# A change to a kernel

A Trainium2 kernel in Tile for eight cores. Each change is traced through the code before it is run; then its result is given, and at the end why.

## The inputs

From the reference program:

~~~python
kernel_name = 'mk_flamingo_gated_d1_seqx_r8_0db9f5'
~~~

The reference program's inputs, by name, type and shape, before any split over the cores:

~~~text
x: bfloat16 [32, 64, 512]
ctx_4096: bfloat16 [32, 64, 512]
g_xattn: bfloat16 [1]
g_ffn: bfloat16 [1]
L0_xattn_Wq: bfloat16 [512, 4096]
L0_xattn_Wk: bfloat16 [512, 512]
L0_xattn_Wv: bfloat16 [512, 512]
L0_xattn_Wo: bfloat16 [4096, 512]
L0_ffn_router_w: bfloat16 [512, 16]
L0_ffn_router_b: bfloat16 [16]
L0_ffn_router_bias: bfloat16 [16]
L0_ffn_ew1: bfloat16 [16, 512, 128]
L0_ffn_eb1: bfloat16 [16, 128]
L0_ffn_ew2: bfloat16 [16, 512, 128]
L0_ffn_eb2: bfloat16 [16, 128]
L0_ffn_ew3: bfloat16 [16, 128, 512]
L0_ffn_eb3: bfloat16 [16, 512]
L0_ffn_sw1: bfloat16 [512, 256]
L0_ffn_sb1: bfloat16 [256]
L0_ffn_sw2: bfloat16 [512, 256]
L0_ffn_sb2: bfloat16 [256]
L0_ffn_sw3: bfloat16 [256, 512]
L0_ffn_sb3: bfloat16 [512]
~~~

## The kernel

This version passes the check below.

~~~python
import math
from concourse import bass, mybir
from concourse.libnrt import (
    PhysicalAddress,
    get_dma_mask_from_physical,
    logical_to_physical_core_id,
)
from concourse.masks import make_identity
BF = mybir.dt.bfloat16
F32 = mybir.dt.float32
ALU = mybir.AluOpType
ACT = mybir.ActivationFunctionType
AX = mybir.AxisListType
D = 512
KT = 4
NB = 4
NG = 4
NH = 8
E = 16
EPS = 1e-5
SCALE = 1.0 / math.sqrt(128.0)
def input_shard_spec():
    ax = ("core_a", "core_b", "hbm")
    return {"x": (ax, None, None), "ctx_4096": (ax, None, None)}
def kernel(tc, ins, outs):
    nc = tc.nc
    ins = {n: v[tuple(slice(None) for _ in v.shape)] for n, v in ins.items()}
    x, ctx = ins["x"], ins["ctx_4096"]
    out = outs[0][:, :, :]
    xf = x.rearrange("(i b) s d -> i (b s) d", i=2)
    cf = ctx.rearrange("(i b) s d -> i (b s) d", i=2)
    outf = out.rearrange("(r i b) s d -> r i (b s) d", r=8, i=2)
    import contextlib
    with contextlib.ExitStack() as st:
        cp = st.enter_context(tc.sbuf_pool(name="const", bufs=1))
        wp = st.enter_context(tc.sbuf_pool(name="work", bufs=3))
        ps = st.enter_context(tc.psum_pool(name="ps", bufs=1))
        st.enter_context(tc.manual_schedule(engines={mybir.EngineType.SP}))
        nc.scalar.preload_act_table_set("exp_and_others")
        ident = cp.tile([128, 128], BF, name="ident")
        make_identity(nc, ident[:])
        mhalf = cp.tile([128, 2], F32, name="mhalf")
        nc.vector.memset(mhalf[:], -0.5)
        warm = cp.tile([128, D], BF, name="warm", tag="warm")
        nc.vector.memset(warm[:], 0.0)
        wps = ps.tile([128, D], F32, name="wps", tag="S", bufs=2)
        for _ in range(88):
            nc.tensor.matmul(wps[:, 0:64], warm[:, 0:128], warm[:, 0:64], start=True, stop=True)
        x_sb = cp.tile([128, 2, D], BF, name="x_sb")
        c_sb = cp.tile([128, 2, D], BF, name="c_sb")
        nc.sync.dma_start(out=x_sb[:, 0, :], in_=xf[0])
        nc.scalar.dma_start(out=x_sb[:, 1, :], in_=xf[1])
        nc.sync.dma_start(out=c_sb[:, 0, :], in_=cf[0])
        nc.scalar.dma_start(out=c_sb[:, 1, :], in_=cf[1])
        wk = cp.tile([128, KT, D], BF, name="wk", tag="wk")
        wv = cp.tile([128, KT, D], BF, name="wv")
        wq_d = ins["L0_xattn_Wq"].rearrange("(p k) n -> p k n", k=KT)
        wo_d = ins["L0_xattn_Wo"].rearrange("(g h p) n -> g p h n", g=NG, p=128)
        wqp = [cp.tile([128, 2, KT, NH * 128], BF, name=f"wq{j}", tag=f"wq{j}") for j in range(2)]
        wq = [wqp[g // 2][:, g % 2] for g in range(NG)]
        wo = [cp.tile([128, NH, D], BF, name=f"wo{g}", tag=f"wo{g}") for g in range(NG)]
        def load_q(g):
            nc.sync.dma_start(out=wq[g], in_=wq_d[:, :, g * 1024:(g + 1) * 1024])
        def load_o(g):
            nc.sync.dma_start(out=wo[g][:], in_=wo_d[g])
        nc.sync.dma_start(out=wk[:], in_=ins["L0_xattn_Wk"].rearrange("(p k) n -> p k n", k=KT))
        for z in range(2):
            nc.sync.dma_start(out=wq[0][:, :, z * 512:(z + 1) * 512], in_=wq_d[:, :, z * 512:(z + 1) * 512])
        nc.sync.dma_start(out=wv[:], in_=ins["L0_xattn_Wv"].rearrange("(p k) n -> p k n", k=KT))
        load_q(1)
        brow = cp.tile([128, 2, 128], BF, name="brow")
        nc.gpsimd.memset(brow[:], 0.0)
        nc.sync.dma_start(out=brow[0:16, 0, :], in_=ins["L0_ffn_eb1"])
        nc.sync.dma_start(out=brow[0:16, 1, :], in_=ins["L0_ffn_eb2"])
        srow = cp.tile([128, 2, 256], BF, name="srow")
        nc.gpsimd.memset(srow[:], 0.0)
        nc.sync.dma_start(out=srow[0:1, 0, :], in_=ins["L0_ffn_sb1"].unsqueeze(0))
        nc.sync.dma_start(out=srow[0:1, 1, :], in_=ins["L0_ffn_sb2"].unsqueeze(0))
        b3 = cp.tile([128, D], BF, name="b3")
        nc.gpsimd.memset(b3[:], 0.0)
        nc.sync.dma_start(out=b3[0:16, :], in_=ins["L0_ffn_eb3"])
        nc.sync.dma_start(out=b3[16:17, :], in_=ins["L0_ffn_sb3"].unsqueeze(0))
        rw = cp.tile([128, KT, E], BF, name="rw")
        nc.sync.dma_start(out=rw[:], in_=ins["L0_ffn_router_w"].rearrange("(p k) n -> p k n", k=KT))
        rbb = cp.tile([128, 2, E], BF, name="rbb")
        nc.gpsimd.memset(rbb[:], 0.0)
        nc.sync.dma_start(out=rbb[0:1, 0, :], in_=ins["L0_ffn_router_b"].unsqueeze(0))
        nc.sync.dma_start(out=rbb[:, 1, :], in_=ins["L0_ffn_router_bias"].partition_broadcast(128))
        gg = cp.tile([128, 2], BF, name="gg")
        nc.sync.dma_start(out=gg[:, 0:1], in_=ins["g_xattn"].partition_broadcast(128))
        nc.sync.dma_start(out=gg[:, 1:2], in_=ins["g_ffn"].partition_broadcast(128))
        for g in range(2, NG):
            load_q(g)
        for g in range(NG):
            load_o(g)
        sw1 = cp.tile([128, KT, 256], BF, name="sw1")
        sw2 = cp.tile([128, KT, 256], BF, name="sw2")
        sw3 = cp.tile([128, 2, D], BF, name="sw3")
        nc.sync.dma_start(out=sw1[:], in_=ins["L0_ffn_sw1"].rearrange("(p k) n -> p k n", k=KT))
        nc.sync.dma_start(out=sw2[:], in_=ins["L0_ffn_sw2"].rearrange("(p k) n -> p k n", k=KT))
        nc.sync.dma_start(out=sw3[:], in_=ins["L0_ffn_sw3"].rearrange("(a p) n -> p a n", p=128))
        ew = cp.tile([128, E, 3 * KT, 128], BF, name="ew")
        for q in range(4):
            es = slice(4 * q, 4 * q + 4)
            nc.sync.dma_start(out=ew[:, es, 0:KT, :], in_=ins["L0_ffn_ew1"][es].rearrange("e (p k) n -> p e k n", k=KT))
            nc.sync.dma_start(out=ew[:, es, KT:2 * KT, :], in_=ins["L0_ffn_ew2"][es].rearrange("e (p k) n -> p e k n", k=KT))
            nc.sync.dma_start(out=ew[:, es, 2 * KT:, :], in_=ins["L0_ffn_ew3"][es].rearrange("e p (k n) -> p e k n", k=KT))
        ewf = ew[:].rearrange("p e k n -> p (e k n)")
        NS, NX = 6, 2
        loop = [None]
        def sl_of(n):
            return bass.ds(loop[0], 1) if n == "i" else slice(n, n + 1)
        def ln_stats(srcs, tag):
            n = len(srcs)
            mv = wp.tile([128, n, 2], F32, name=f"mv{tag}")
            for i, s in enumerate(srcs):
                stt = wp.tile([128, 6], F32, name=f"bst{tag}{i}", tag="bst")
                nc.vector.bn_stats(out=stt[:], in_=s)
                nc.vector.bn_aggr(out=mv[:, i, :], in_=stt[:])
            return mv
        def ln_rstd(mv, n, tag):
            rs = wp.tile([128, n], F32, name=f"rs{tag}")
            nc.gpsimd.tensor_scalar_add(rs[:], mv[:, :, 1], EPS)
            nc.gpsimd.tensor_tensor(out=rs[:], in0=rs[:], in1=mhalf[:, 0:n], op=ALU.pow)
            return rs
        def ln_apply(src, dst, mv, rs, i):
            nc.vector.tensor_scalar(out=dst, in0=src, scalar1=mv[:, i, 0:1], scalar2=rs[:, i:i + 1], op0=ALU.subtract, op1=ALU.mult)
        hsT_all = cp.tile([128, KT, NB, 2, 64], BF, name="hsT_all")
        hsT = [hsT_all[:, :, :, z, :] for z in range(2)]
        def transpose_rows(src):
            pt = ps.tile([128, KT, 128], BF, name="pt", tag="T", bufs=2)
            sv = src.rearrange("p (c k) -> p k c", k=KT)
            for k in range(KT):
                nc.tensor.transpose(pt[:, k, :], sv[:, k, :], ident[:])
            return pt
        mvx = ln_stats([x_sb[:, i, :] for i in range(2)], "a")
        rsx = None
        for i in range(2):
            pt = transpose_rows(c_sb[:, i, :])
            (nc.scalar.copy if i == 0 else nc.vector.tensor_copy)(
                hsT[0][:, :, 2 * i:2 * i + 2], pt[:].rearrange("p k (b s) -> p k b s", b=2))
            if i == 0:
                rsx = ln_rstd(mvx, 2, "a")
        xns = []
        for i in range(2):
            xn = wp.tile([128, D], BF, name=f"xn{i}", tag="xn", bufs=2)
            ln_apply(x_sb[:, i, :], xn[:], mvx, rsx, i)
            xns.append(xn)
        for i in range(2):
            pt = transpose_rows(xns[i][:])
            (nc.vector.tensor_copy if i == 0 else nc.scalar.copy)(
                hsT[1][:, :, 2 * i:2 * i + 2], pt[:].rearrange("p k (b s) -> p k b s", b=2))
        kT = [cp.tile([128, NB, 128], BF, name=f"kT{g}") for g in range(NG)]
        vv = [cp.tile([128, D], BF, name=f"vv{b}") for b in range(NB)]
        qT = [[cp.tile([128, 2, NH, 64], BF, name=f"qT{g}_{t}", tag=f"qT{0 if (g, t) == (3, 0) else g}_{t}") for t in range(2)] for g in range(NG)]
        oT = [[cp.tile([128, NH, 128], BF, name=f"oT{g}_{t}") for t in range(2)] for g in range(NG)]
        def k_proj(g, part):
            pk = ps.tile([128, NB, 64], F32, name="pk", tag="Q", bufs=2)
            for k in range(KT):
                nc.tensor.matmul(pk[:], wk[:, k, g * 128:(g + 1) * 128], hsT[part][:, k], start=k == 0, stop=k == KT - 1)
            dst = kT[g][:, :, part * 64:part * 64 + 64]
            if g % 2 == 0:
                nc.vector.tensor_scalar_mul(dst, pk[:], SCALE)
            else:
                nc.scalar.activation(dst, pk[:], ACT.Copy, scale=SCALE)
        def v_proj(b):
            pk = ps.tile([128, D], F32, name="pk", tag="Q", bufs=2)
            for k in range(KT):
                nc.tensor.matmul(pk[:], hsT_all[:, k, b].rearrange("p z s -> p (z s)"), wv[:, k, :], start=k == 0, stop=k == KT - 1)
            nc.vector.tensor_copy(vv[b][:], pk[:])
        def q_proj(g, hp, on_dve=None, t=None):
            bs = slice(0, NB) if t is None else slice(2 * t, 2 * t + 2)
            nb = bs.stop - bs.start
            pq = ps.tile([128, 2, nb, 64], F32, name="pq", tag="Q", bufs=2)
            for hh in range(2):
                h = 2 * hp + hh
                for k in range(KT):
                    nc.tensor.matmul(pq[:, hh], wq[g][:, k, h * 128:(h + 1) * 128], hsT[1][:, k, bs], start=k == 0, stop=k == KT - 1)
            for z in ((0, 1) if t is None else (t,)):
                dst = qT[g][z][:, :, 2 * hp:2 * hp + 2, :].rearrange("p b h s -> p h b s")
                src = pq[:, :, 2 * z:2 * z + 2, :] if t is None else pq[:]
                (nc.vector.tensor_copy if (on_dve if on_dve is not None else z) else nc.scalar.copy)(dst, src)
        po = [ps.tile([128, D], F32, name=f"po{i}", tag="P", bufs=2) for i in range(2)]
        def o_proj(g, t, half):
            for h in range(4 * half, 4 * half + 4):
                nc.tensor.matmul(po[t][:], oT[g][t][:, h, :], wo[g][:, h, :], start=g == 0 and h == 0, stop=g == 3 and h == 7)
        def s_stage(g, b):
            s_ps = ps.tile([128, 4, 128], F32, name="s_ps", tag="S", bufs=2)
            for j in range(4):
                nc.tensor.matmul(s_ps[:, j, :], qT[g][b // 2][:, b % 2, 2 * j:2 * j + 2, :].rearrange("p h s -> p (h s)"), kT[g][:, b, :], start=True, stop=True)
            nm = wp.tile([128, 4], F32, name="nm", tag="nm")
            nc.vector.tensor_reduce(out=nm[:], in_=s_ps[:], axis=AX.X, op=ALU.max, negate=True)
            p_sb = wp.tile([128, 4, 128], BF, name="p_sb", tag="p_sb")
            sm = wp.tile([128, 4], F32, name="sm", tag="sm")
            for j in range(4):
                nc.scalar.activation(p_sb[:, j, :], s_ps[:, j, :], ACT.Exp, bias=nm[:, j:j + 1], scale=1.0, accum_out=sm[:, j:j + 1])
            return p_sb, sm
        def norm_stage(p_sb, sm):
            ri = wp.tile([128, 4], F32, name="ri", tag="ri")
            nc.vector.reciprocal(ri[:], sm[:])
            pn = wp.tile([128, 4, 128], BF, name="pn", tag="pn", bufs=3)
            nc.gpsimd.tensor_mul(pn[:], p_sb[:], ri[:].unsqueeze(2).to_broadcast([128, 4, 128]))
            return pn
        def t_stage(pn):
            t_ps = ps.tile([128, 4, 128], BF, name="t_ps", tag="T", bufs=2)
            for j in range(4):
                nc.tensor.transpose(t_ps[:, j, :], pn[:, j, :], ident[:])
            pT = wp.tile([128, 4, 128], BF, name="pT", tag="pT", bufs=2)
            nc.vector.tensor_copy(pT[:], t_ps[:])
            return pT
        def av_stage(g, b, pT, on_act=False, tag="T"):
            o_ps = ps.tile([128, NH, 64], F32, name="o_ps", tag=tag, bufs=2)
            nc.tensor.matmul(o_ps[:].rearrange("p h s -> p (h s)"), vv[b][:, g * 128:(g + 1) * 128], pT[:].rearrange("p j c -> p (j c)"), start=True, stop=True)
            (nc.scalar.copy if on_act else nc.vector.tensor_copy)(oT[g][b // 2][:, :, b % 2 * 64:b % 2 * 64 + 64], o_ps[:])
        x1 = cp.tile([128, 2, D], F32, name="x1")
        xT = cp.tile([128, 2, KT, 128], BF, name="xT")
        gT = cp.tile([128, 2, 128], BF, name="gT")
        tg = cp.tile([128, 2], F32, name="tg")
        tie_i = cp.tile([128, E], mybir.dt.int32, name="tie_i")
        rbias = cp.tile([128, E], F32, name="rbias")
        g8 = cp.tile([128, 2, 8], F32, name="g8")
        gate = cp.tile([128, 2, E + 1], BF, name="gate")
        tie_f = cp.tile([128, E], F32, name="tie_f")
        keyc = cp.tile([128, E], F32, name="keyc")
        kp = cp.tile([128, 1], F32, name="kp")
        kp_i = cp.tile([128, 1], mybir.dt.int32, name="kp_i")
        ones = cp.tile([128, 128], BF, name="ones")
        mask = cp.tile([128, 2, E], BF, name="mask")
        key = cp.tile([128, 2, 2, E], F32, name="key")
        k16 = cp.tile([128, 2, E], F32, name="k16")
        offs = cp.tile([128, 2, 32], mybir.dt.int32, name="offs")
        hot = cp.tile([128, 2, E], BF, name="hot")
        def gates():
            nc.gpsimd.iota(tie_i[:], pattern=[[1, E]], base=0, channel_multiplier=0)
            nc.vector.tensor_copy(tie_f[:], tie_i[:])
            nc.vector.tensor_scalar_add(keyc[:], tie_f[:], 1.0)
            nc.gpsimd.iota(kp_i[:], pattern=[[1, 1]], base=1, channel_multiplier=1)
            nc.vector.memset(kp[:], -1.0)
            nc.vector.tensor_copy(kp[0:16, :], kp_i[0:16, :])
            nc.gpsimd.memset(gT[:], 0.0)
            nc.gpsimd.memset(ones[:], 1.0)
            nc.scalar.activation(tg[:], gg[:], ACT.Exp, scale=2.0)
            nc.vector.tensor_scalar_add(tg[:], tg[:], 1.0)
            nc.vector.reciprocal(tg[:], tg[:])
            nc.vector.tensor_scalar(out=tg[:], in0=tg[:], scalar1=-2.0, scalar2=1.0, op0=ALU.mult, op1=ALU.add)
            nc.vector.scalar_tensor_tensor(out=rbias[:], in0=tie_f[:], scalar=-5e-7, in1=rbb[:, 1, :], op0=ALU.mult, op1=ALU.add)
            nc.vector.memset(g8[:], -1e30)
            nc.vector.memset(gate[:], 1.0)
        def chain(t, hold=(0, 0)):
            nc.vector.scalar_tensor_tensor(out=x1[:, t, :], in0=po[t][:], scalar=tg[:, 0:1], in1=x_sb[:, t, :], op0=ALU.mult, op1=ALU.add)
            yield
            mv = ln_stats([x1[:, t, :]], f"b{t}")
            yield
            rs = ln_rstd(mv, 1, f"b{t}")
            yield
            xn = wp.tile([128, D], BF, name=f"xm{t}", tag="xn", bufs=2)
            ln_apply(x1[:, t, :], xn[:], mv, rs, 0)
            yield
            for _ in range(hold[0]):
                yield
            pt = transpose_rows(xn[:])
            nc.vector.tensor_copy(xT[:, t], pt[:])
            yield
            lg_ps = ps.tile([128, E], F32, name="lg_ps", tag="T", bufs=2)
            for k in range(KT):
                nc.tensor.matmul(lg_ps[:], xT[:, t, k, :], rw[:, k, :], start=k == 0, stop=False)
            nc.tensor.matmul(lg_ps[:], ones[:], rbb[:, 0, :], start=False, stop=True)
            yield
            nlm = wp.tile([128, 1], F32, name="nlm", tag="nlm")
            nc.vector.tensor_reduce(out=nlm[:], in_=lg_ps[:], axis=AX.X, op=ALU.max, negate=True)
            pe_ = wp.tile([128, E], F32, name="pe_", tag="pe_")
            pse = wp.tile([128, 1], F32, name="pse", tag="pse")
            nc.scalar.activation(pe_[:], lg_ps[:], ACT.Exp, bias=nlm[:], scale=1.0, accum_out=pse[:])
            yield
            pri = wp.tile([128, 1], F32, name="pri", tag="pri")
            nc.vector.reciprocal(pri[:], pse[:])
            yield
            sc = wp.tile([128, E], F32, name="sc", tag="sc")
            nc.vector.scalar_tensor_tensor(out=sc[:], in0=pe_[:], scalar=pri[:], in1=rbias[:], op0=ALU.mult, op1=ALU.add)
            yield
            nc.vector.tensor_reduce(out=g8[:, t, 0:4], in_=sc[:].rearrange("p (a b) -> p a b", b=4), axis=AX.X, op=ALU.max)
            yield
            gs8 = wp.tile([128, 8], F32, name="gs8", tag="gs8")
            nc.vector.max(out=gs8[:], in_=g8[:, t, :])
            yield
            msk = wp.tile([128, 4], F32, name="msk", tag="msk")
            nc.vector.tensor_scalar(out=msk[:], in0=g8[:, t, 0:4], scalar1=gs8[:, 1:2], scalar2=1.0, op0=ALU.is_ge, op1=ALU.subtract)
            yield
            mg = wp.tile([128, E], F32, name="mg", tag="mg")
            nc.vector.scalar_tensor_tensor(
                out=mg[:].rearrange("p (a b) -> p a b", b=4),
                in0=msk[:].unsqueeze(2).to_broadcast([128, 4, 4]), scalar=1e30,
                in1=sc[:].rearrange("p (a b) -> p a b", b=4), op0=ALU.mult, op1=ALU.add)
            yield
            ms8 = wp.tile([128, 8], F32, name="ms8", tag="ms8")
            nc.vector.max(out=ms8[:], in_=mg[:])
            yield
            nc.vector.tensor_scalar(out=mask[:, t, :], in0=mg[:], scalar1=ms8[:, 1:2], scalar2=None, op0=ALU.is_ge)
            yield
            for _ in range(hold[1]):
                yield
            cnt = ps.tile([128, E], F32, name="cnt", tag="QT"[t], bufs=2)
            nc.tensor.matmul(cnt[:], ones[:], mask[:, t, :], start=True, stop=True)
            nc.vector.scalar_tensor_tensor(out=gate[:, t, 0:E], in0=mg[:], scalar=ms8[:, 1:2], in1=sc[:], op0=ALU.is_ge, op1=ALU.mult)
            yield
            nc.vector.scalar_tensor_tensor(out=key[:, t, 0, :], in0=cnt[:], scalar=0.5, in1=keyc[:], op0=ALU.is_ge, op1=ALU.mult)
            yield
            nc.vector.max(out=k16[:, t, 0:8], in_=key[:, t, 0, :])
            yield
            nc.vector.tensor_scalar(out=offs[:, t, 1:9], in0=k16[:, t, 0:8], scalar1=1.0, scalar2=1536.0, op0=ALU.max, op1=ALU.mult)
            if t == 1:
                nc.vector.tensor_tensor(out=offs[:, 1, 0:1], in0=k16[:, 0, NS:NS + 1], in1=k16[:, 1, NS:NS + 1], op=ALU.max)
            yield
            gate_T(t)
            nc.vector.tensor_scalar(out=hot[:, t, 0:8], in0=k16[:, t, 0:8], scalar1=kp[:], scalar2=None, op0=ALU.is_equal)
            nc.vector.tensor_copy(offs[:, t, 21:22], k16[:, t, NS:NS + 1])
            yield
        def more_slots(t):
            nc.vector.scalar_tensor_tensor(out=key[:, t, 1, :], in0=key[:, t, 0, :], scalar=k16[:, t, 7:8], in1=key[:, t, 0, :], op0=ALU.is_lt, op1=ALU.mult)
            nc.vector.max(out=k16[:, t, 8:16], in_=key[:, t, 1, :])
            nc.vector.tensor_scalar(out=offs[:, t, 9:1 + E], in0=k16[:, t, 8:16], scalar1=1.0, scalar2=1536.0, op0=ALU.max, op1=ALU.mult)
            nc.vector.tensor_copy(offs[:, t, 20:21], k16[:, t, NS + NX:NS + NX + 1])
            nc.vector.tensor_scalar(out=hot[:, t, 8:16], in0=k16[:, t, 8:16], scalar1=kp[:], scalar2=None, op0=ALU.is_equal)
        def gate_T(t):
            gT_ps = ps.tile([17, 128], BF, name="gT_ps", tag="QT"[t], bufs=2)
            nc.tensor.transpose(gT_ps[:], gate[:, t, :], ident[:])
            nc.vector.tensor_copy(gT[0:17, t, :], gT_ps[:])
        nh, htag = [0], ["hh"]
        def block(t, w1, w2, bias, gate_s, w3):
            nh[0] += 1
            hp = ps.tile([128, 2, 128], F32, name="hp", tag="Q" if nh[0] <= 2 else "QT"[nh[0] // 2 % 2], bufs=2)
            for j, w in ((1, w2), (0, w1)):
                for k in range(KT):
                    nc.tensor.matmul(hp[:, j, :], w(k), xT[:, t, k, :], start=k == 0, stop=k == KT - 1)
            g2 = wp.tile([128, 128], BF, name="g2", tag="g2", bufs=4)
            nc.scalar.activation(g2[:], hp[:, 1, :], ACT.Identity, bias=bias[2], scale=0.5 if gate_s is None else 1.0)
            th = wp.tile([128, 128], F32, name="th", tag="th", bufs=4)
            nc.scalar.activation(th[:], hp[:, 0, :], ACT.Tanh, bias=bias[0], scale=0.5)
            yield
            if gate_s is not None:
                h2 = g2
                g2 = wp.tile([128, 128], BF, name="g3", tag="g3", bufs=2)
                nc.vector.tensor_mul(g2[:], h2[:], gate_s)
                yield
            sl = wp.tile([128, 128], F32, name="sl", tag="sl", bufs=2)
            nc.vector.scalar_tensor_tensor(out=sl[:], in0=hp[:, 0, :], scalar=bias[1], in1=g2[:], op0=ALU.add, op1=ALU.mult)
            yield
            hh = wp.tile([128, 128], BF, name="hh", tag="hs" if gate_s is None else htag[0], bufs=4 if htag[0] == "hh" and gate_s is not None else 2)
            nc.vector.scalar_tensor_tensor(out=hh[:], in0=th[:], scalar=1.0, in1=sl[:], op0=ALU.add, op1=ALU.mult)
            yield (hh, w3)
        def shared_block(t, a):
            cs = slice(a * 128, a * 128 + 128)
            return block(t, lambda k: sw1[:, k, cs], lambda k: sw2[:, k, cs], [scol[:, j, a:a + 1] for j in range(3)], None, sw3[:, a, :])
        o1 = [{}, {}]
        def slot_block(t, n, gate_s, bc, z):
            o = o1[t][n] - 1536
            return block(
                t,
                lambda k: ewf[:, bass.ds(o + k * 128, 128)],
                lambda k: ewf[:, bass.ds(o + (KT + k) * 128, 128)],
                [bc[:, j, z:z + 1] for j in range(3)], gate_s, ewf[:, bass.ds(o + 2 * KT * 128, 512)])
        y = [None, None]
        def down(t, h, w3, first=False):
            nc.tensor.matmul(y[t][:], h, w3, start=first, stop=False)
        gsb = cp.tile([128, 2, NS, 128], BF, name="gsb", tag="wk")
        def gate_bc(t, ns, dst):
            gp = ps.tile([128, len(ns), 128], F32, name="gp", tag="S", bufs=2)
            for z, n in enumerate(ns):
                nc.tensor.matmul(gp[:, z, :], hot[:, t, sl_of(n)].to_broadcast([128, 128]), gT[:, t, :], start=True, stop=True)
            nc.scalar.activation(dst, gp[:], ACT.Copy, scale=0.5)
        bcol = [cp.tile([128, 3, NS], F32, name=f"bcol{t}") for t in range(2)]
        scol = cp.tile([128, 3, 2], F32, name="scol")
        def bias_cols(t, sl, n, dst):
            bp = ps.tile([128, 2, n], F32, name="bp", tag="S", bufs=2)
            for j in range(2):
                nc.tensor.matmul(bp[:, j, :], brow[:, j, :], hot[:, t, sl], start=True, stop=True)
            nc.scalar.activation(dst[:, 0, :], bp[:, 0, :], ACT.Copy, scale=0.5)
            nc.vector.tensor_copy(dst[:, 1:3, :], bp[:])
        def shared_cols():
            bp = ps.tile([128, 2, 2], F32, name="bp", tag="S", bufs=2)
            for j in range(2):
                for a in range(2):
                    nc.tensor.matmul(bp[:, j, a:a + 1], srow[:, j, a * 128:a * 128 + 128], ident[:, 0:1], start=True, stop=True)
            nc.scalar.activation(scol[:, 0, :], bp[:, 0, :], ACT.Copy, scale=0.5)
            nc.scalar.activation(scol[:, 2, :], bp[:, 1, :], ACT.Copy, scale=0.5)
            nc.vector.tensor_copy(scol[:, 1, :], bp[:, 0, :])
        def gates_bc(t):
            bias_cols(t, slice(0, NS), NS, bcol[t])
            for i in range(0, NS, 3):
                gate_bc(t, list(range(i, i + 3)), gsb[:, t, i:i + 3, :])
        why = "offsets are built from expert indices 0..15"
        PE_ = [mybir.EngineType.PE]
        def slot_regs(t, n0, n):
            _, v = nc.values_load_multi_w_load_instructions(
                offs[0:1, t, 1 + n0:1 + n0 + n], engines=PE_, min_val=1536, max_val=16 * 1536, skip_runtime_bounds_check_because=why)
            o1[t].update(zip(range(n0, n0 + n), v))
        def one_slot(t, n, gate_s, bc, z):
            htag[0] = "hx"
            *_, (h, w3) = slot_block(t, n, gate_s, bc, z)
            htag[0] = "hh"
            nc.tensor.matmul(y[t][:], h[:], w3, start=False, stop=True)
        def overflow_tile(t):
            more_slots(t)
            gx = wp.tile([128, NX, 128], BF, name="gx", tag="gx", bufs=1)
            bx = wp.tile([128, 3, NX], F32, name="bx", tag="bx", bufs=1)
            ns = list(range(NS, NS + NX))
            slot_regs(t, NS, NX)
            gate_bc(t, ns, gx[:])
            bias_cols(t, slice(NS, NS + NX), NX, bx)
            for z, n in enumerate(ns):
                one_slot(t, n, gx[:, z, :], bx, z)
            more = nc.values_load(offs[0:1, t, 20:21], min_val=0, max_val=16, skip_runtime_bounds_check_because=why)
            with tc.If(more > 0):
                with tc.For_i(NS + NX, E, 1) as i:
                    _, (o,) = nc.values_load_multi_w_load_instructions(
                        offs[0:1, t, bass.ds(i + 1, 1)], engines=PE_, min_val=1536, max_val=16 * 1536,
                        skip_runtime_bounds_check_because=why)
                    o1[t]["i"] = o
                    loop[0] = i
                    gs = wp.tile([128, 1, 128], BF, name="gs", tag="gs", bufs=1)
                    gate_bc(t, ["i"], gs[:])
                    bi = wp.tile([128, 3, 1], F32, name="bi", tag="bi", bufs=1)
                    bias_cols(t, bass.ds(i, 1), 1, bi)
                    one_slot(t, "i", gs[:, 0, :], bi, 0)
        def overflow():
            _, v = nc.values_load_multi_w_load_instructions(
                offs[0:1, 1, 0:1 + NS], min_val=0, max_val=16 * 1536, skip_runtime_bounds_check_because=why)
            o1[1] = dict(enumerate(nc.s_assert_within(r, min_val=1536, max_val=16 * 1536, skip_runtime_bounds_check_because=why) for r in v[1:]))
            with tc.If(v[0] > 0):
                for t in range(2):
                    live = nc.values_load(offs[0:1, t, 21:22], min_val=0, max_val=16, skip_runtime_bounds_check_because=why)
                    with tc.If(live > 0):
                        overflow_tile(t)
        res = [cp.tile([128, D], BF, name=f"res{t}", tag=("warm", "res1")[t]) for t in range(2)]
        rv = [cp.tile([128, 8, w], BF, name=f"rv{z}", tag=g) for z, (w, g) in enumerate(((D, "wq0"), (D // 2, "wq1"), (D // 2, "wo0")))]
        ccs = []
        def bias3(t, start=False):
            nc.tensor.matmul(y[t][:], gT[:, t, :], b3[:], start=start, stop=False)
        ready, n_down = [[], []], [0, 0]
        def down(t, final=False):
            h, w3 = ready[t].pop(0)
            nc.tensor.matmul(y[t][:], h[:], w3, start=n_down[t] == 0, stop=final)
            n_down[t] += 1
        def blk(t, b):
            g = b()
            next(g)
            if ready[t]:
                down(t)
            for r in g:
                if r is not None:
                    ready[t].append(r)
        def run(t, blocks, between, lag, last=False, drain=True, tail=()):
            cur = None
            def steps(g, n):
                for j, r in enumerate(g):
                    between(n, j)
                    if r is not None:
                        ready[t].append(r)
            for n, b in enumerate(blocks):
                g = b()
                next(g)
                while len(ready[t]) > lag:
                    down(t)
                if cur is not None:
                    steps(*cur)
                cur = (g, n)
            for f in tail:
                f()
            steps(*cur)
            while ready[t] and drain:
                down(t, last and len(ready[t]) == 1)
        def open_y(t):
            y[t] = ps.tile([128, D], F32, name=f"y{t}", tag="P", bufs=2)
        def finish_res(t):
            for hs in halves[t]:
                nc.vector.scalar_tensor_tensor(out=res[t][:, hs], in0=y[t][:, hs], scalar=tg[:, 1:2], in1=x1[:, t, hs], op0=ALU.mult, op1=ALU.add)
            nc.sync.dma_start(out=outf[0, t], in_=res[t][:])
        halves = [[slice(0, D)], [slice(0, D // 2), slice(D // 2, D)]]
        def send(t):
            if t == 0:
                ccs.append(st.enter_context(tc.collective(
                    replica_groups=[list(range(8))], shared_outs=[r[:] for r in rv], sems=3)))
            cc = ccs[0]
            for arm in tc.SwitchCoreId([mybir.EngineType.Pool, mybir.EngineType.SP]):
                rank = arm.logical % 8
                if rank == 0 and t == 0:
                    cc.wait_entry_barrier(synchronizes=[r[:] for r in rv])
                if rank != 0:
                    src = arm.pa.phys
                    dst = logical_to_physical_core_id(arm.logical - rank, arm.node_id_4, trn_type="TRN2")
                    mask = get_dma_mask_from_physical(src, dst)
                    pa = PhysicalAddress.from_phys(dst)
                    es = [e for e in range(16) if mask >> e & 1][:8]
                    m = sum(1 << e for e in es)
                for z, hs in enumerate(halves[t]):
                    sem, dstt = cc.sems[t + z], rv[t + z]
                    if rank == 0:
                        cc.wait_inc(sem, 7 * 8, acquire=[dstt[:]])
                        nc.sync.dma_start(out=outf[1:8, t].rearrange("r p d -> p r d")[:, :, hs], in_=dstt[:, 1:8, :])
                    else:
                        cc.remote_dma(dstt[:, rank, :], res[t][:, hs], remote_sem=sem, pid=pa.pnc, routing_id=pa.rid, dma_engine_mask=m)
        def O(g, t):
            return [lambda h=h: o_proj(g, t, h) for h in range(2)]
        def Q(g, ps_, t=None):
            return [lambda p=p: q_proj(g, p, t=t) for p in ps_]
        def V(*bs):
            return [lambda b=b: v_proj(b) for b in bs]
        units = [(g, 2 * t + b) for t in range(2) for g in range(NG) for b in range(2)]
        npump = [(0, 0)] * 10 + [(0, 2), (1, 0), (1, 1), (2, 3), (3, 4), (4, 0)]
        SH0 = [lambda a=a: blk(0, lambda: shared_block(0, a)) for a in range(2)]
        SL0 = [lambda n=n: blk(0, lambda: slot_block(0, n, gsb[:, 0, n, :], bcol[0], n)) for n in range(NS)]
        fills = [
            (Q(1, (1, 2)), V(0)), (Q(1, (3,)), Q(2, (0,)) + V(1)),
            (Q(2, (1,)), Q(2, (2,))), (Q(2, (3,)), Q(3, (0, 1), 0)),
            (Q(3, (2, 3), 0), O(0, 0)[:1]), ([], O(0, 0)[1:]),
            ([], O(1, 0)), (V(2), []),
            ([], O(2, 0)), (V(3), []),
            ([], O(3, 0)), (Q(3, (0, 1), 1), []),
            (Q(3, (2, 3), 1), O(0, 1)[:1]), ([], O(0, 1)[1:]),
            ([], O(1, 1)[:1] + SH0[:1]), ([], O(1, 1)[1:]),
        ]
        for part in range(2):
            for g in range(NG):
                k_proj(g, part)
        for hp in range(4):
            q_proj(0, hp, hp % 2 == 1)
        q_proj(1, 0)
        pns = {}
        side = chain(0)
        for u, (g, b) in enumerate(units):
            pre, post = fills[u]
            def pump(n):
                for _ in range(n):
                    next(side, None)
            if u == 13:
                open_y(0)
            if u >= 2 and not pre:
                pT = t_stage(pns[u - 2])
            sp = s_stage(g, b)
            for f in pre:
                f()
            if u >= 2 and pre:
                pT = t_stage(pns[u - 2])
            pump(npump[u][0])
            for f in post:
                f()
            if u >= 2:
                av_stage(*units[u - 2], pT, on_act=u >= 8 and (u % 2 == 0 or u >= 14), tag="TQ"[u >= 14])
            pns[u] = norm_stage(*sp)
            pump(npump[u][1])
            if u == 8:
                gates()
                shared_cols()
        ET = mybir.EngineType
        with tc.manual_schedule(engines={ET.PE, ET.Activation, ET.DVE}):
            w2, w3 = O(2, 1), O(3, 1)
            pT = t_stage(pns[14])
            SH0[1]()
            av_stage(*units[14], pT, on_act=True, tag="Q")
            pT = t_stage(pns[15])
            w2[0]()
            for _ in side:
                pass
            av_stage(*units[15], pT, tag="Q")
            w2[1]()
            for f in w3:
                f()
            slot_regs(0, 0, NS)
            gates_bc(0)
            bias3(0)
            c1 = chain(1)
            def pump(k):
                for _ in range(k):
                    next(c1, None)
            pump(3)
            open_y(1)
            plan = [[0, 0, 1], [0, 0, 1], [1, 1, 1], [2, 2, 2], [1, 1, 2], [1, 0, 0]]
            gens = []
            def start_shared():
                bias3(1, start=True)
                n_down[1] = 1
                for a in range(2):
                    gens.append(shared_block(1, a))
                    next(gens[-1])
                while ready[0]:
                    down(0)
            run(0, [lambda n=n: slot_block(0, n, gsb[:, 0, n, :], bcol[0], n) for n in range(NS)],
                lambda n, j: pump(plan[n][j]), 1, drain=False, tail=[start_shared])
            for g in gens:
                for r in g:
                    if r is not None:
                        ready[1].append(r)
                pump(3)
            for _ in c1:
                pass
        overflow()
        with tc.manual_schedule(engines={ET.PE, ET.Activation, ET.DVE}):
            down(0, True)
            gates_bc(1)
            finish_res(0)
            bias3(1)
        send(0)
        with tc.manual_schedule(engines={ET.PE, ET.Activation, ET.DVE}):
            run(1, [lambda n=n: slot_block(1, n, gsb[:, 1, n, :], bcol[1], n) for n in range(NS)],
                lambda n, j: None, 1, last=True)
            finish_res(1)
        send(1)
~~~

## The check

Each version is built for the chip and then run in the instruction-level simulator with its race detector on. The run must end, and the outputs must be finite and agree with the reference within bounds. A version can fail by a data race, a semaphore race, a deadlock, NaN or inf, wrong values, a read of memory that it has not written, or a refusal by the build. The simulator fills memory that was never written with NaN and refuses most reads of bytes that still belong to an earlier tile. Tile gives a tile its slot at its first write; tiles of one tag take their slots in the order in which the code first writes them, while other ready work may be reordered; a deadlock over slots is found when the kernel is built.

## Change 1, to the kernel above

~~~diff
--- before.py
+++ after.py
@@ -106,7 +106,7 @@
             nc.sync.dma_start(out=ew[:, es, KT:2 * KT, :], in_=ins["L0_ffn_ew2"][es].rearrange("e (p k) n -> p e k n", k=KT))
             nc.sync.dma_start(out=ew[:, es, 2 * KT:, :], in_=ins["L0_ffn_ew3"][es].rearrange("e p (k n) -> p e k n", k=KT))
         ewf = ew[:].rearrange("p e k n -> p (e k n)")
-        NS, NX = 6, 2
+        NS, NX = 3, 2
         loop = [None]
         def sl_of(n):
             return bass.ds(loop[0], 1) if n == "i" else slice(n, n + 1)
~~~

### Trace

1. The diff has one hunk: `NS, NX = 6, 2` becomes `NS, NX = 3, 2`. It touches the shapes of `gsb` (tag `wk`) and `bcol`, the `offs` and `k16` columns, the `gates_bc` trips, the register counts, the block lists of both `run` calls, and the overflow range. Through `nh` it also changes which PSUM tag (`Q` or `T`) each later `hp` gets.

2. Shapes. `gsb` becomes 2·3·128·2 = 1536 bytes in tag `wk`, whose other tile holds 4·512·2 = 4096 bytes. `bcol` shrinks to 3·3 floats. `range(0, NS, 3)` makes one trip, filling `gsb` 0..2. All three indices used by `slot_block` are written. Closed.

3. Does the overflow path still cover every expert? Main slots are 0..2, the `NX` slots are 3 and 4, and `tc.For_i(NS + NX, E, 1)` covers 5..15. The test `k16[:, t, NS:NS + 1]` reads column 3, which `nc.vector.max(out=k16[:, t, 0:8]` writes. The `more` test reads column 5, from the same write. `offs` columns 1..3 feed `slot_regs(0, 0, NS)`. More work goes into overflow, with the same sums. Closed by these indices.

4. Does `plan`, with six rows, break on three blocks? `between(n, j)` uses rows 0..2, so there is no index error. The open question is what `chain(1)` has reached when `start_shared` reads `xT[:, 1]`. `pump(3)` reaches the `ln_rstd` yield. Block 0's steps pump once at j=2, giving `ln_apply`. Block 1's steps pump once at j=2, giving `pt = transpose_rows(xn[:])` and `nc.vector.tensor_copy(xT[:, t], pt[:])`. The tail runs after block 1's steps, so `xT[:, 1]` is written just in time. No unwritten read arises here.

5. PSUM tags by hand, from `"Q" if nh[0] <= 2 else "QT"[nh[0] // 2 % 2]`. The two `SH0` blocks are nh 1 and 2: Q, Q. Slot blocks are nh 3, 4, 5: T, Q, Q. The two shared blocks of tile 1 are now nh 6 and 7: 6//2 = 3 and 7//2 = 3, so T and T. With six slots they were nh 9 and 10: 9//2 = 4 gives Q and 10//2 = 5 gives T, so only one of them sat in T.

6. Tag `T` has `bufs=2`. First writes in PE order from block 0 onward are: hp3 (T), then `pt` of chain 1 (T), then in `start_shared` hp6 (T) and hp7 (T). hp3 is released by block 0's `sl`, already issued on DVE. `pt` is released by the copy into `xT`, also issued. So hp6 and hp7 get the two slots, and `T` is full.

7. Who releases hp6? The last reader is the DVE instruction `nc.vector.scalar_tensor_tensor(out=sl[:], in0=hp[:, 0, :], ...)`, after the generator's first yield. `start_shared` only calls `next(gens[-1])` once per block. The remaining parts come from `for g in gens: for r in g:`, after `run` returns.

8. What comes between? `run` does `for f in tail: f()` and then `steps(*cur)` on block 2, with `plan[2]` = [1, 1, 1]. At j=0 the pump advances chain 1 from its `xT` yield to `lg_ps = ps.tile([128, E], F32, name="lg_ps", tag="T", bufs=2)` and its matmuls. That third `T` tile needs hp6's slot. At j=1 the pump emits `nc.vector.tensor_reduce(out=nlm[:], in_=lg_ps[:], ...)` on DVE.

9. Can DVE run the shared `sl` first? The region is `tc.manual_schedule(engines={ET.PE, ET.Activation, ET.DVE})`, so those queues keep code order, and the Trainium skill's PSUM page says VectorE's queue is strict FIFO. The order on DVE is block 2's `sl`, then the `nlm` reduce, and only later the `sl` of shared block 0. The cycle is: `lg_ps` matmul waits for hp6's slot; that waits for the shared `sl`; that stands behind the `nlm` reduce; that waits for `lg_ps`. No instruction breaks it.

10. Remaining places, briefly. `y[1]` takes `po[1]`'s slot, whose reader is chain 1's first step, already pumped. `ready[0]` keeps block 2's `hh` until `down(0, True)`. Neither adds a fault.

11. The slot cycle on tag `T` is independent of data and schedule, and is met while the kernel is being built. Before it, no shape or index faults. Forecast: a deadlock over PSUM slots between `lg_ps` and the two shared `hp` tiles.

Verdict before the run: it deadlocks (chance of passing: 4 in 100).

### Result

The version deadlocked.

~~~text
concourse.bass_interp.DeadlockException: Deadlock detected!
Tile lg_ps_1372 (needed by I-1373, InstMatmult from kernel.py::266) is waiting for a slot of tag 'T' of pool 'ps' (bufs=2); all of that tag's slots are held by hp_1342, hp_1355.
If the tiles on a line above must be live at the same time, raise bufs= for their tag or give some of them another tag.
Core 0, ins I-1374, InstMatmult from kernel.py::266 deadlocked waiting for instruction I-1373, InstMatmult from kernel.py::266 to start in instruction I-1374
Core 0, ins I-1375, InstMatmult from kernel.py::266 deadlocked waiting for instruction I-1374, InstMatmult from kernel.py::266 to start in instruction I-1375
Core 0, ins I-1377, InstMatmult from kernel.py::267 deadlocked waiting for instruction I-1376, InstMatmult from kernel.py::266 to start in instruction I-1377
Core 0, ins I-1381, InstTensorReduce from kernel.py::270 deadlocked waiting for instruction I-1377, InstMatmult from kernel.py::267 to complete in instruction I-1381
Core 0, ins I-1384, InstActivation from kernel.py::273 deadlocked waiting for instruction I-1381, InstTensorReduce from kernel.py::270 to complete in instruction I-1384
Core 0, ins I-1386, InstTensorScalarPtr from kernel.py::349 deadlocked waiting for instruction I-1381, InstTensorReduce from kernel.py::270 to start in instruction I-1386
Core 0, ins I-1388, InstReciprocal from kernel.py::276 deadlocked waiting for instruction I-1384, InstActivation from kernel.py::273 to complete in instruction I-1388
Core 0, ins I-1388, InstReciprocal from kernel.py::276 deadlocked waiting for instruction I-1386, InstTensorScalarPtr from kernel.py::349 to start in instruction I-1388
Core 0, ins I-1390, InstTensorScalarPtr from kernel.py::346 deadlocked waiti
~~~

## Why change 1 failed

Another version passed the same check. Against the failing version:

~~~diff
--- before.py
+++ after.py
@@ -106,7 +106,7 @@
             nc.sync.dma_start(out=ew[:, es, KT:2 * KT, :], in_=ins["L0_ffn_ew2"][es].rearrange("e (p k) n -> p e k n", k=KT))
             nc.sync.dma_start(out=ew[:, es, 2 * KT:, :], in_=ins["L0_ffn_ew3"][es].rearrange("e p (k n) -> p e k n", k=KT))
         ewf = ew[:].rearrange("p e k n -> p (e k n)")
-        NS, NX = 3, 2
+        NS, NX = 6, 2
         loop = [None]
         def sl_of(n):
             return bass.ds(loop[0], 1) if n == "i" else slice(n, n + 1)
@@ -327,14 +327,15 @@
             nc.vector.tensor_copy(gT[0:17, t, :], gT_ps[:])
         nh, htag = [0], ["hh"]
         def block(t, w1, w2, bias, gate_s, w3):
-            nh[0] += 1
-            hp = ps.tile([128, 2, 128], F32, name="hp", tag="Q" if nh[0] <= 2 else "QT"[nh[0] // 2 % 2], bufs=2)
+            x_ = htag[0] == "hx"
+            nh[0] += not x_
+            hp = ps.tile([128, 2, 128], F32, name="hp", tag="T" if htag[0] == "hx" else "-QQTQQTQTQQ"[nh[0]] if nh[0] <= 10 else "QT"[nh[0] // 2 % 2], bufs=2)
             for j, w in ((1, w2), (0, w1)):
                 for k in range(KT):
                     nc.tensor.matmul(hp[:, j, :], w(k), xT[:, t, k, :], start=k == 0, stop=k == KT - 1)
-            g2 = wp.tile([128, 128], BF, name="g2", tag="g2", bufs=4)
+            g2 = wp.tile([128, 128], BF, name="g2", tag="g2x" if x_ else "g2", bufs=2 if x_ else 4)
             nc.scalar.activation(g2[:], hp[:, 1, :], ACT.Identity, bias=bias[2], scale=0.5 if gate_s is None else 1.0)
-            th = wp.tile([128, 128], F32, name="th", tag="th", bufs=4)
+            th = wp.tile([128, 128], F32, name="th", tag="thx" if x_ else "th", bufs=2 if x_ else 4)
             nc.scalar.activation(th[:], hp[:, 0, :], ACT.Tanh, bias=bias[0], scale=0.5)
             yield
             if gate_s is not None:
@@ -586,11 +587,6 @@
                     down(0)
             run(0, [lambda n=n: slot_block(0, n, gsb[:, 0, n, :], bcol[0], n) for n in range(NS)],
                 lambda n, j: pump(plan[n][j]), 1, drain=False, tail=[start_shared])
-            for g in gens:
-                for r in g:
-                    if r is not None:
-                        ready[1].append(r)
-                pump(3)
             for _ in c1:
                 pass
         overflow()
@@ -599,6 +595,10 @@
             gates_bc(1)
             finish_res(0)
             bias3(1)
+            for g in gens:
+                for r in g:
+                    if r is not None:
+                        ready[1].append(r)
         send(0)
         with tc.manual_schedule(engines={ET.PE, ET.Activation, ET.DVE}):
             run(1, [lambda n=n: slot_block(1, n, gsb[:, 1, n, :], bcol[1], n) for n in range(NS)],
~~~

`NS = 3` moves tile 1's two shared blocks to `nh` 6 and 7. In `"QT"[nh[0] // 2 % 2]` both give 3 % 2 = 1, so both `hp` tiles go in tag `T`, which has `bufs=2`. The message names them as holders: `hp_1342, hp_1355`.

`start_shared` advances each generator only to its first yield, so neither tile's last reader, the DVE `sl`, is issued. Block 2 is now the last block, so its steps follow that tail under `plan[2]` = [1, 1, 1]. The first pump emits `lg_ps`, a third `T` tile; the second emits its reduce, I-1381. The shared `sl` comes later on the manually ordered DVE. So `lg_ps` waits for a slot that only an instruction behind its own reader can free.

With six slots, the passing kernel pumped row 2, and so `lg_ps`, before the tail, and `nh` 9 and 10 gave Q and T.

Hunk 1 alone turns the failing version back into the first kernel, which passes the check, so it cures the cycle. Hunk 2's table also puts `nh` 9 and 10 both in Q, and hunks 3 and 4 move the rest of the two shared generators later; none of these is run with `NS = 3`. The deciding fact is the message's: both slots of `T` are held while `lg_ps` waits. A slot is freed only after its tile's last access, and the code puts that access behind the reduce.

On a chip. The build stops while the instructions are being ordered, so no program exists and nothing reaches a chip.

The trace in hindsight. Steps 5 to 9 decided it: the tag count for `nh` 6 and 7, the single `next(gens[-1])`, and the DVE order of the `nlm` reduce before the shared `sl`. The message confirms the two holders, the waiting `lg_ps` and the reduce I-1381 held behind it; its text is cut at I-1390, so the closing link, the shared `sl`, rests on the code. Steps 2, 3 and 10 named no second fault, and this run does not test them in full, since the build stopped first.

To carry over. When a count changes how many blocks run before a tail that opens generators halfway, recompute the PSUM tag of each later tile and the pump position of the side chain, and check that no third tile of a two-slot tag is first written before an open tile's last reader where that reader is issued on a manually ordered engine behind an instruction that waits for the third tile.
